# A change to a kernel

A Trainium2 kernel in raw Bass. Each change is traced through the code before it is run; then its result is given, and at the end why.

## The inputs

From the reference program:

~~~python
kernel_name = 'mk_adj_preln_d2_adj_256_403b32'
_drawn_inputs = setup_inputs
def setup_inputs(seed: int = 0):
    np.random.seed(seed)
    _w = jnp.asarray
    def _rec_inputs():
        import jax
        import jax.numpy as jnp
        _gk = jax.random.key(seed)
        x = -0.0005146 + 1 * jax.random.normal(jax.random.fold_in(_gk, 1), (8, 2048, 256), jnp.float32)
        _a = jax.random.bernoulli(jax.random.fold_in(_gk, 2), 0.015625, (8, 2048, 2048))
        _a = jnp.logical_or(_a, jnp.swapaxes(_a, -1, -2))
        _a = jnp.logical_or(_a, jnp.eye(2048, dtype=bool))
        adj = _a.astype(jnp.int32)
        return x, adj
    x, adj = _rec_inputs()
    def _L0_gnn_setup():
        import jax, jax.numpy as jnp
        import numpy as np
        B, N, C, OUT, S = (4, 2048, 256, 256, 25)
        DENSITY = 0.008
        key = jax.random.key(seed)
        kA, kX, kW = jax.random.split(key, 3)
        A = jax.random.bernoulli(kA, DENSITY, (B, N, N)).astype(jnp.int32)
        X = jax.random.normal(kX, (B, N, C), dtype=jnp.float32)
        W = jax.random.normal(kW, (2 * C, OUT), dtype=jnp.float32) * np.float32(1.0 / np.sqrt(2 * C))
        b = jnp.zeros((OUT,), dtype=jnp.float32)
        return {'A': A, 'X': X, 'W': W, 'b': b}
    _L0_gnn_all = _L0_gnn_setup()
    _L0_gnn_in = {k: v for k, v in _L0_gnn_all.items() if k in ('W', 'b', )}
    del _L0_gnn_all
    def _L1_gnn_setup():
        import jax, jax.numpy as jnp
        import numpy as np
        NEG_INF = -1000000000000.0
        ALPHA = 0.2
        key = jax.random.key(seed)
        k1, k2, k3, k4, k5 = jax.random.split(key, 5)
        B, N, Cin, Cout = (8, 2048, 256, 256)
        x = jax.random.normal(k1, (B, N, Cin), dtype=jnp.float32)
        mask = jax.random.randint(k2, (B, N, N), 0, 2, dtype=jnp.int32)
        W = jax.random.normal(k3, (Cout, Cin), dtype=jnp.float32) * Cin ** (-0.5)
        a = jax.random.normal(k4, (2, Cout), dtype=jnp.float32) * Cout ** (-0.5)
        bias = jax.random.normal(k5, (Cout,), dtype=jnp.float32)
        return {'x': x, 'mask': mask, 'W': W, 'a': a, 'bias': bias}
    _L1_gnn_all = _L1_gnn_setup()
    _L1_gnn_in = {k: v for k, v in _L1_gnn_all.items() if k in ('W', 'a', 'bias', )}
    del _L1_gnn_all
    return {
        "x": x,
        "adj": adj,
        "L0_gnn_W": _L0_gnn_in["W"],
        "L0_gnn_b": _L0_gnn_in["b"],
        "L1_gnn_W": _L1_gnn_in["W"],
        "L1_gnn_a": _L1_gnn_in["a"],
        "L1_gnn_bias": _L1_gnn_in["bias"],
    }
def setup_inputs(seed=0):
    import zlib
    import numpy as np
    out = dict(_drawn_inputs(seed))
    spreads = {'L0_gnn_b': (0.0, 0.1)}
    factors = {'L1_gnn_a': 2.941}
    for name, (base, spread) in spreads.items():
        noise = np.random.default_rng([zlib.crc32(name.encode()), seed]).standard_normal(out[name].shape)
        drawn = base * np.exp(spread * noise) if base else spread * noise
        out[name] = jnp.asarray(drawn.astype(out[name].dtype))
    for name, factor in factors.items():
        out[name] = (out[name] * factor).astype(out[name].dtype)
    return out
~~~

## The kernel

This version passes the check below. Parts that the changes do not touch are left out, as marked.

~~~python
from contextlib import ExitStack
import numpy as np
import concourse.bass as bass
from concourse import mybir
ALU = mybir.AluOpType
ACT = mybir.ActivationFunctionType
AX = mybir.AxisListType
BF16 = mybir.dt.bfloat16
F32 = mybir.dt.float32
I32 = mybir.dt.int32
P = 128
B, N, C = 8, 2048, 256
S = 25
T = 4
QR = T * P
ROWS = B * N
QUADS = ROWS // QR
QB = N // QR
NJ = N // P
LAG = QB
AHEAD = QB + 1
TRING = 2 * QB
RING = 2 * QB
GB = 8
NG = N // GB
TOP = 32
HW = C + 4
KC = C // P
EPS = 1e-5
SLOPE = 0.2
BIG = float(2 ** 40)
RISE = 1.0 - SLOPE
FAR = float(2 ** 60)
LONE = BIG - float(np.float32(RISE)) * FAR
PADKEY = -1000.0
BR = N + 1
SW = S
WORD = 2.0 ** 15
TOP_WORD = 2.0 ** 23
C_ID, C_BASE, C_J, C_POW, C_CODE = 0, P, P + NG, P + NG + GB, P + NG + 2 * GB
C_HOT = C_CODE + QUADS
C_ALL = C_HOT + TRING // QB * NJ
HOT_TILES = (1, 3)
HOT = 2
HOT_BUFS = 4
STEPS = {
    "index": (-1, QUADS - 2),
    "load_index": (0, QUADS - 3),
    "table": (0, QUADS - 1 - AHEAD),
    "table_rows": (1, QUADS - AHEAD),
    "gather": (0, QUADS - 2),
    "project": (1, QUADS - 2),
    "attend": (LAG, QUADS - 2),
    "attended": (LAG + 1, QUADS - 2),
}
LAST = QUADS - 1
KNOWN = (QB - 1) * (T // 2)
TASKS = [(a, 0, NJ // 2) for a in (LAST - 5, LAST - 4)]
TASKS += [(a, 0, KNOWN) for a in (LAST - 3, LAST - 2, LAST - 1)]
TASKS += [(a, KNOWN, NJ // 2 - KNOWN) for a in (LAST - 3, LAST - 2, LAST - 1)]
TASKS += [(LAST, 0, NJ // 2)]
FINISHED = [LAST - 4, LAST - 3, LAST - 2, LAST - 1, LAST]
PROJECTED_AFTER = {1: LAST - 1, 4: LAST}
SCORES_AT = {(0, 6, 0): 1, (2, 3, 0): 3, (3, 3, 0): 4, (5, 0, 0): 6, (5, 1, 0): 7, (6, 1, 0): 8}
MAXIMA_AT = {(0, 6, 1): 1, (2, 3, 1): 3, (3, 3, 1): 4, (5, 0, 1): 6, (5, 1, 1): 7, (6, 1, 1): 8}
TURNED_AT = {(0, 2, 1): (LAST - 1, 1), (1, 0, 0): (LAST - 1, 2), (1, 3, 0): (LAST - 1, 3),
             (2, 0, 1): (LAST, 1), (3, 0, 0): (LAST, 2), (4, 0, 0): (LAST, 3)}
LAYER0_AT = {(0, 3, 0): (LAST - 1, 1), (1, 0, 1): (LAST - 1, 2), (1, 3, 1): (LAST - 1, 3),
             (2, 1, 0): (LAST, 1), (3, 0, 1): (LAST, 2), (4, 0, 1): (LAST, 3)}
CODES_AT = {(1, 1, 0): 1}
MASKS_AT = {(0, 0): 0, (0, 1): 1}
HOMES = [0, 1, 2, 3, 0, 2, 3, 0, 2]
RESCALED_AT = {(5, 0): 0, (6, 0): 1, (6, 1): 2}
TASK_AT = [NJ // 2 * (LAST - 5) + sum(n for _, _, n in TASKS[:k]) for k in range(len(TASKS))]
def shape_constants():
    c = np.zeros((P, C_ALL), np.float32)
    c[:, C_ID:C_ID + P] = np.eye(P)
    c[:, C_BASE:C_BASE + NG] = TOP_WORD + (NG - 1 - np.arange(NG)) * WORD + (2.0 ** GB - 1)
    c[:, C_J:C_J + GB] = np.arange(GB) + (TOP_WORD / WORD - 1) * GB
    c[:, C_POW:C_POW + GB] = 2.0 ** np.arange(GB)
    for q in range(QUADS):
        c[:, C_CODE + q] = BR * (q // QB % (TRING // QB)) + N + 0.25
    for b in range(TRING // QB):
        for k in range(NJ):
            c[:, C_HOT + b * NJ + k] = BR * b + QR * (k // T) + T * np.arange(P) + k % T
    return c
class Uses:
    def __init__(self, **per_step):
        self.per_step = per_step
        self.n = 0
    def start(self, s, lo):
        self.n = 0
        for kind, uses in self.per_step.items():
            first, last = STEPS[kind]
            if lo > last:
                self.n = self.n + uses * (last - first + 1)
            elif lo >= first:
                self.n = self.n + (s - first) * uses
    def next(self):
        self.n = self.n + 1
        return self.n
class Count:
    def __init__(self, done=0):
        self.k = done
    def next(self):
        self.k += 1
        return self.k
def bank1_uses():
    return Uses(attend=2, gather=T, project=1)
def bank2_uses():
    return Uses(gather=T, index=2)
def two_layers(nc, x, adj, w0, b0, w1, a1, bias1, consts, out, table, xmid, nmask):
    rows = lambda ap: ap.rearrange("b n c -> (b n) c")
    x_r, adj_r, out_r = rows(x), rows(adj), rows(out)
    quad = lambda ap, q: ap[bass.ds(q * QR, QR), :].rearrange("(p t) c -> p t c", t=T)
    tile = lambda ap, q, t: quad(ap, q)[:, t, :]
    table_quad = lambda r: table[bass.ds(r * QR + r // QB, QR), :].rearrange("(p t) c -> p t c", t=T)
    with ExitStack() as ctx:
        def sb(name, shape, dt):
            return ctx.enter_context(nc.sbuf_tensor(name, shape, dt))
        def psum(name, shape, dt):
            return ctx.enter_context(nc.psum_tensor(name, shape, dt))
        def sem(name):
            return ctx.enter_context(nc.semaphore(name))
# ... lines 125 to 157 left out
        bits = sb("bits", [P, 2 * NG], I32)
# ... lines 159 to 244 left out
        hot_made, hot_used = sem("hot_made"), sem("hot_used")
# ... lines 246 to 249 left out
        b2_full, b2_free = sem("b2_full"), sem("b2_free")
        ix_step = sem("ix_step")
# ... lines 252 to 281 left out
        block = ctx.enter_context(nc.Block())
        def is_hot(s, t):
            return s < LAST - 1 and t in HOT_TILES
        def hot_before(s, t):
            return len(HOT_TILES) * min(s, LAST - 1) + (sum(u < t for u in HOT_TILES) if s < LAST - 1 else 0)
        def landed(s, t):
            tiles = [(r, u) for r in range(s + 1) for u in (t % 2, t % 2 + 2) if (r, u) <= (s, t)]
            return sum(S - HOT if is_hot(r, u) else S for r, u in tiles)
        def schedule(step):
            for s in range(0, LAST - 1):
                step(s, s, {kind for kind, (first, last) in STEPS.items() if first <= s <= last})
# ... lines 293 to 310 left out
            def store_table(q):
                sp.wait_ge(h_made, T * (q - QB) + T)
                sp.nop(nofuse=True)
                sp.dma_start(table_quad(q % TRING), x_ln[:, :, :]).then_inc(table_out, 16)
            def load_x_ln(q):
                sp.wait_ge(table_out, 16 * (q - QB))
                sp.nop(nofuse=True)
                sp.dma_start(x_ln[:, :, :], quad(x_r, q)).then_inc(xln_in, 16)
            def load_adj(q, t):
                if not (isinstance(q, int) and q == 0 and t < 2):
                    sp.wait_ge(nm_made, T * q + t - 1)
                    sp.nop(nofuse=True)
                sp.dma_start(adj_i[:, t % 2, :], tile(adj_r, q, t)).then_inc(adj_in[t % 2], 16)
            def turned_masks(a, c):
                if c > 1:
                    sp.wait_ge(pen_made, NJ * a + 2 * c - 2)
                    sp.nop(nofuse=True)
                for t in range(T):
                    sp.dma_start_transpose(nm_c[:, c % 2, :, t * P:(t + 1) * P],
                                           nm_q[:, t, 2 * c * P:2 * (c + 1) * P]).then_inc(nm_c_in[c % 2], 16)
# ... lines 331 to 399 left out
            def load_mask(q, arrived, uses):
                for u in range(2):
                    sp.wait_ge(nm_out[u], 16 * 2 * (q + 1))
                for ready, count in uses:
                    sp.wait_ge(ready, count)
                sp.dma_start(nm_of[q], quad(nmask, q)).then_inc(arrived, 16)
            def attended(a):
                n = LAST - 4 + FINISHED.index(a)
                sp.wait_ge(out_made, n + 2)
                sp.dma_start(quad(out_r, a), o_q[:, :, :]).then_inc(out_out, 16)
                sp.wait_ge(out_out, 16 * (n + 1))
            def load_rows(s):
                sp.dma_start(x_q[:, :, :], quad(x_r, s)).then_inc(x_in, 16)
            def store_xmid(s):
                sp.wait_ge(x1_made, T * s + T)
                sp.dma_start(quad(xmid, s), x1_q[:, :, :]).then_inc(x1_out, 16)
                sp.wait_ge(x1_out, 16 * (s + 1))
# ... lines 417 to 508 left out
        def _(act):
# ... lines 510 to 516 left out
            def setup_weights():
# ... lines 518 to 531 left out
                ins.then_inc(set_act, 1)
            def index_masks(q, pair, first, places=(0, 1)):
                for u in places:
                    t = 2 * pair + u
                    act.wait_ge(adj_in[u], 16 * (2 * q + pair + 1))
                    if not (first and pair == 0):
                        act.wait_ge(nm_out[u], 16 * (2 * q + pair))
                        act.wait_ge(packed, 2 * q + pair)
                    by_tile = adj_i[:, u, :].rearrange("p (q r t) -> p q t r", q=QB, t=T)
                    nc.scalar.activation(nm_t[:, u, :].rearrange("p (q t r) -> p q t r", q=QB, t=T), by_tile,
# ... lines 542 to 546 left out
            def normalise(q, first_col, src, dst, ready, made):
                act.wait_ge(ready, q + 1)
                for t in range(T):
                    c = first_col + t
                    nc.scalar.activation(dst[:, t, :], src[:, t, :], ACT.Relu, bias=shift[:, c:c + 1],
                                         scale=rstd[:, c:c + 1]).then_inc(made, 1)
            def project(q, normalised=h2_q, between=lambda: None):
                normalise(q, T, x1_q, normalised, ln2_ready, h2_made)
                act.wait_ge(proj_pe, 2 * q + 1)
                nc.scalar.activation(h2_t[:, :, :], acc[:, 0:KC, :], ACT.Copy).then_inc(h2t_made, 1)
                between()
                act.wait_ge(b1_full, b1.next())
                nc.scalar.activation(a2_all[:, bass.ds((q % RING) * QR, QR)], bank1[:, :], ACT.Copy
                                     ).then_inc(b1_free, 1)
            def hidden(q):
                act.wait_ge(proj_pe, 2 * q + 2)
                nc.scalar.activation(hid[:, bass.ds((q % RING) * T, T), 1:C + 3], acc[:, :, 0:C + 2], ACT.Copy
                                     ).then_inc(hid_made, 1)
            def leaky(h, j, row, rises):
                act.wait_ge(wgt_made, h + 1)
                nc.scalar.activation(pen[:, j % 2, :], row, ACT.Relu, bias=rises[:, j:j + 1], scale=RISE
                                     ).then_inc(lin_made, 1)
            def weights(h, j, slopes):
                act.wait_ge(wgt_used, h + 1)
                act.wait_ge(pen_made, h + 1)
                nc.scalar.activation(wgt_part(j), pen[:, j % 2, :], ACT.Exp, bias=slopes[:, j:j + 1]
                                     ).then_inc(wgt_made, 1)
            def rising_part(a, j):
                c = j // 2
                act.wait_ge(nm_c_in[c % 2], 16 * T * (NJ // 4 * a + c // 2 + 1))
                leaky(NJ * a + j, j, a1_b[:, :], a2_rise)
            def chunk(a, c):
                for j in (2 * c, 2 * c + 1):
                    weights(NJ * a + j, j, a2_slope)
                    if j + 2 < NJ:
                        rising_part(a, j + 2)
            def row_scores(to):
                act.wait_ge(b1_full, b1.next())
                nc.scalar.activation(to, bank1[:, :], ACT.Copy).then_inc(b1_free, 1)
            def row_maxima(to, read=lambda: None):
                act.wait_ge(b1_full, b1.next())
                read()
                nc.scalar.activation(to, bank1_b[0:3, 0:QR], ACT.Copy).then_inc(b1_free, 1)
            def maxima_read():
                act.sem_inc(rows_read, 1)
            def task_part(k, i):
                if k == 0:
                    rising_part(TASKS[0][0], i)
                    return
                rises = rise_last if k > 1 else a2_rise
                j = 2 * TASKS[k][1] + i
                leaky(2 * TASK_AT[k] + i, j, a1_rows[k], rises)
            def task_starts(k, i):
                if i == 0:
                    act.wait_ge(b1_free, b1.n + 1)
                    if k == 2:
                        act.wait_ge(cols_made, 1)
                task_part(k, i)
            def rescaling(i):
                act.wait_ge(dist_made, i + 1)
                nc.scalar.activation(scale_p[:, i, :], scale_p[:, i, :], ACT.Exp).then_inc(scale_made, 1)
# ... lines 608 to 655 left out
            def hot_widened(s, t):
                if not is_hot(s, t):
                    return
                act.wait_ge(idx_ready, 2 * s + t // 2 + 1)
                nc.scalar.activation(hot_idx_w[:, t % 2, :, :], idx[:, t, S - HOT:S].unsqueeze(2).to_broadcast([P, HOT, P]), ACT.Copy
                                     ).then_inc(hot_wide, 1)
            def hot_row_copy(s, t):
                if not is_hot(s, t):
                    return
                n = hot_before(s, t)
                act.wait_ge(hot_turned, n + 1)
                nc.scalar.activation(agg[:, t % 2, :], highest[:, 0:HOT * P], ACT.Copy).then_inc(hot_rows, 1)
                act.wait_ge(hot_rows, 2 * n + 1)
                nc.scalar.activation(highest[:, :].rearrange("p (t m) -> p t m", t=T),
                                     ident.unsqueeze(1).to_broadcast([P, T, P]), ACT.Copy, scale=0.0
                                     ).then_inc(hot_rows, 1)
            def cat_copy():
                act.wait_ge(b1_full, b1.next())
                nc.scalar.activation(cat_t, bank1[:, :], ACT.Copy).then_inc(b1_free, 1)
# ... lines 675 to 677 left out
                def attended(c):
                    if "attend" in stages:
                        chunk(a, c)
                def gathered(t):
                    if "gather" in stages:
                        cat_copy()
                        if t + 1 < T:
                            hot_row_copy(s, t + 1)
                        if t + 2 < T:
                            hot_widened(s, t + 2)
# ... lines 688 to 722 left out
            BIG_B = big_c[:, :]
# ... lines 724 to 736 left out
        def _(dve):
# ... lines 738 to 747 left out
            dve.sem_inc(agg_made, 2)
            dve.sem_inc(b2_free, 1)
            dve.sem_inc(out_made, 1)
            def statistics(cols, sources, ready, arrived=lambda c: None):
                lo, hi = cols
                chain, cnt = ln_step, Count()
# ... lines 754 to 762 left out
                v, y, n = var[:, lo:hi], rstd[:, lo:hi], nwt[:, lo:hi]
                nc.vector.tensor_scalar(v, mv[:, lo:hi, 1], EPS, None, ALU.add).then_inc(chain, 1)
                dve.wait_ge(chain, cnt.next())
                nc.vector.tensor_scalar(rsq_i[:, lo:hi], v.bitcast(I32), 1, None, ALU.arith_shift_right
                                        ).then_inc(chain, 1)
                dve.wait_ge(chain, cnt.next())
# ... lines 769 to 781 left out
            def bias_parts():
                cnt = Count()
                dve.wait_ge(bias_in, 96)
                for r in range(3):
                    nc.vector.tensor_copy(bias_p[:, :], bias_3[:, :]).then_inc(bias_step, 1)
                    dve.wait_ge(bias_step, cnt.next())
                    if r == 0:
                        nc.vector.tensor_scalar(bias_rows[:, :], bias_p[:, :], cst[0:3, 0:1], None, ALU.mult
                                                ).then_inc(bias_step, 1)
                    else:
# ... lines 792 to 800 left out
            def table_alone():
                dve.wait_ge(xln_in, 16)
                dve.wait_ge(first_made, NJ)
                statistics((0, T), [(t, x_ln[:, t, :]) for t in range(T)], ln1_ready)
            def statistics_of_step(s, stages):
                dve.wait_ge(x1_made, T * s + T)
                if "table" in stages:
                    dve.wait_ge(xln_in, 16 * (s + 2))
                    cols, src = (0, 2 * T), [(t, x_ln[:, t, :]) for t in range(T)]
                else:
                    cols, src = (T, 2 * T), []
                src = src + [(T + t, x1_q[:, t, :]) for t in range(T)]
                statistics(cols, src, ln2_ready)
                if "table" in stages:
                    dve.wait_ge(ln2_ready, s + 1)
                    dve.sem_inc(ln1_ready, 1)
            def top_rounds(src, ix_n, between=lambda r: None):
                for r in range(TOP // 8):
                    seen = []
                    for u in range(2):
                        if r > 0:
                            dve.wait_ge(ix_step, gone[u])
                        nc.vector.max(top[:, u, 8 * r:8 * r + 8], src[:, u, :]).then_inc(ix_step, 1)
                        seen.append(ix_n.next())
                    gone = []
                    if r < TOP // 8 - 1:
                        for u in range(2):
                            dve.wait_ge(ix_step, seen[u])
                            nc.vector.match_replace(src[:, u, :], top[:, u, 8 * r:8 * r + 8], src[:, u, :], PADKEY
                                                    ).then_inc(ix_step, 1)
                            gone.append(ix_n.next())
                        between(r)
                dve.wait_ge(ix_step, seen[1])
            def index_words(q, pair):
                words = bank1[:, :].rearrange("p (u g) -> p u g", u=2)
                b2.next()
                dve.wait_ge(packed, 2 * q + pair + 1)
                base = word_base.unsqueeze(1).to_broadcast([P, 2, NG])
                nc.vector.scalar_tensor_tensor(key2[:, :, :], words, -(2.0 ** GB - 1.5), base, ALU.is_gt, ALU.mult
                                               ).then_inc(ix_step, 1)
                dve.wait_ge(ix_step, 1)
                nc.vector.tensor_tensor(key[:, :, :], key2[:, :, :], words, ALU.add).then_inc(b2_free, 1)
                nc.vector.tensor_copy(code[:, :], cst[:, bass.ds(q + C_CODE, 1)]).then_inc(ix_step, 1)
            def index_rounds(ix_n, between, first=lambda r: None, second=lambda r: None):
                dve.wait_ge(ix_step, 2)
                top_rounds(key, ix_n, first)
                words = TOP + SW
                picked = top[:, :, :].rearrange("p u k -> p (u k)")[:, 0:words].unsqueeze(2)
                picked_i = picked.bitcast(I32).to_broadcast([P, words, GB])
                picked = picked.to_broadcast([P, words, GB])
                powers = pow_i[:, :].unsqueeze(1).to_broadcast([P, words, GB])
                place = cst[:, C_J:C_J + GB].unsqueeze(1).to_broadcast([P, words, GB])
                flat = lambda x: x.rearrange("p u g -> p (u g)")[:, 0:words * GB]
                by_word = lambda x: x.rearrange("p (k j) -> p k j", j=GB)
                nc.vector.tensor_tensor(by_word(bits[:, 0:words * GB]), picked_i, powers,
                                        ALU.bitwise_and).then_inc(ix_step, 1)
                ix_n.next()
                nc.vector.scalar_tensor_tensor(by_word(flat(key2[:, :, :])), picked, GB / WORD, place,
                                               ALU.mult, ALU.subtract).then_inc(ix_step, 1)
                dve.wait_ge(ix_step, ix_n.next())
                nc.vector.scalar_tensor_tensor(flat(key[:, :, :]), bits[:, 0:words * GB], 0.0, flat(key2[:, :, :]),
                                               ALU.is_gt, ALU.mult).then_inc(ix_step, 1)
                between()
                dve.wait_ge(ix_step, ix_n.next())
                top_rounds(key[:, :, 0:SW * GB], ix_n, second)
            def index_write(pair, ix_n):
                nc.vector.tensor_scalar(idx[:, 2 * pair:2 * pair + 2, :], top[:, :, :], -1.0, code[:, 0:1],
                                        ALU.mult, ALU.add).then_inc(idx_ready, 1)
                dve.sem_clear(ix_step)
            def index_rest(pair, between):
                ix_n = Count(2)
                index_rounds(ix_n, between)
                index_write(pair, ix_n)
            def hot_rows_made(s, t, groups=range(NJ // HOT_BUFS)):
                if not is_hot(s, t):
                    return
                n = hot_before(s, t)
                for k in [HOT_BUFS * g + i for g in groups for i in range(HOT_BUFS)]:
                    if k == 0:
                        dve.wait_ge(hot_rows, 2 * n + 1)
                    if k >= HOT_BUFS:
                        dve.wait_ge(hot_used, NJ * n + k - HOT_BUFS + 1)
                    col = C_HOT + s // QB % (TRING // QB) * NJ + k
                    nc.vector.tensor_scalar(hot_bufs[k % HOT_BUFS], agg[:, t % 2, :], cst[:, col:col + 1], None, ALU.is_equal
                                            ).then_inc(hot_made, 1)
            def maximum(s, t):
                dve.wait_ge(near_in[t % 2], 16 * landed(s, t))
                rows = near[:, t % 2 * S:, :]
                pairs = [rows[:, k:k + 2, :].rearrange("p a c -> p (a c)") for k in range(0, S - HOT - 1, 2)]
                if is_hot(s, t):
                    dve.wait_ge(hot_used, NJ * (hot_before(s, t) + 1))
                elif t % 2 == 0:
                    pairs.append(rows[:, S - HOT:S, :].rearrange("p a c -> p (a c)"))
                else:
                    pairs.append(tab[:, 0:HOT, :].rearrange("p a c -> p (a c)"))
                mx_n = Count()
                if is_hot(s, t):
                    nc.vector.tensor_tensor(highest[:, :], pairs[0], highest[:, :], ALU.max).then_inc(mx_step, 1)
                    others = pairs[1:]
                else:
                    nc.vector.tensor_tensor(highest[:, :], pairs[0], pairs[1], ALU.max).then_inc(mx_step, 1)
                    others = pairs[2:]
                for pair in others:
                    dve.wait_ge(mx_step, mx_n.next())
                    nc.vector.tensor_tensor(highest[:, :], pair, highest[:, :], ALU.max).then_inc(mx_step, 1)
                dve.wait_ge(mx_step, mx_n.next())
                nc.vector.tensor_tensor(agg[:, t % 2, :], rows[:, S - HOT - 1, :], highest[:, 0:C], ALU.max
                                        ).then_inc(mx_step, 1)
                dve.wait_ge(mx_step, mx_n.next())
                nc.vector.tensor_tensor(agg[:, t % 2, :], agg[:, t % 2, :], highest[:, C:2 * C], ALU.max).then_inc(agg_made, 1)
                dve.sem_clear(mx_step)
            def residual0(s, t, lo):
                if t == 0:
                    dve.wait_ge(x_in, 16 * (s + 1))
                    dve.wait_ge(h_in, 16 * QB * (s // QB + 1))
                    if lo > 0:
                        dve.wait_ge(h2_made, T * s)
                b2.next()
                dve.wait_ge(b2_full, T * s + t + 1)
                nc.vector.scalar_tensor_tensor(x1_q[:, t, :], bank1[:, 0:C], 0.0, x_q[:, t, :], ALU.max, ALU.add
                                               ).then_inc(b2_free, 1)
                dve.wait_ge(b2_free, b2.n + 1)
                dve.sem_inc(x1_made, 1)
            def largest(scores, non_edges, scratch, tiles, as_n, to=amax):
                for t in tiles:
                    nc.vector.tensor_tensor_reduce(
                        out=scratch, in0=scores, in1=non_edges[:, t, :], scale=1.0,
                        scalar=-3.0e38, op0=ALU.subtract, op1=ALU.max, accum_out=to[:, t:t + 1]
                        ).then_inc(as_step, 1)
                    dve.wait_ge(as_step, as_n.next())
            def column_scores(a, lo=0, hi=NJ, slopes=a2_slope, rises=a2_rise):
                batch = (a % RING) // QB
                scores = hid[:, bass.ds(batch * NJ + lo, hi - lo), C + 2]
                nc.vector.tensor_scalar(slopes[:, lo:hi], scores, SLOPE, None, ALU.mult)
                return nc.vector.tensor_scalar(rises[:, lo:hi], scores, RISE, None, ALU.mult)
            def attend_setup(a, lo):
                as_n = Count()
                dve.wait_ge(nm_in, 16 * (a + 1))
                dve.wait_ge(a2_made, a + 1)
                dve.nop(nofuse=True)
                for t in range(T):
                    largest(a2_row, nm_q, junk, (t,), as_n)
                    hot_rows_made(a + LAG, 1, (t,))
                dve.wait_ge(hid_made, a + LAG)
                column_scores(a)
                row_setup(a, diag, as_n, lambda: None)
            def row_setup(a, diagonals, as_n, between, amax=amax[:, :], nmax=nmax[:, :]):
                nc.vector.tensor_copy(a1_c[:, :], hid[:, bass.ds((a % RING) * T, T), C + 1]).then_inc(as_step, 1)
                as_n.next()
                nc.vector.tensor_scalar(lone[:, :], amax, -BIG / 2, None, ALU.is_lt).then_inc(as_step, 1)
                lone_n = as_n.next()
                nc.vector.scalar_tensor_tensor(cmax[:, :], amax, -BIG / 2, amax, ALU.is_ge, ALU.mult
# ... lines 953 to 961 left out
                nc.vector.tensor_tensor(rest[:, :], a1_c[:, :], cmax[:, :], ALU.add).then_inc(as_step, 1)
                between()
                dve.wait_ge(as_step, as_n.next())
                nc.vector.scalar_tensor_tensor(rmax[:, :], rest[:, :], SLOPE, rest[:, :], ALU.mult, ALU.max
# ... lines 966 to 980 left out
                dve.sem_clear(as_step)
            def attend_end(a, k=None):
                af_n = Count()
                h = NJ * (a + 1) if k is None else 2 * (TASK_AT[k] + TASKS[k][2])
# ... lines 985 to 997 left out
            def keep_part(k):
                i = TASKS[k][0] - (LAST - 3)
                dve.wait_ge(wgt_used, 2 * (TASK_AT[k] + TASKS[k][2]) + 4)
                nc.vector.tensor_copy(sum_p[:, i, :], acc[:, :, 0])
                nc.vector.tensor_copy(part[TASKS[k][0]][:, :, :], acc[:, :, 1:C + 1]).then_inc(acc_read, 1)
# ... lines 1003 to 1028 left out
            def last_quads():
# ... lines 1030 to 1032 left out
                def largest_known(a, tiles, as_n):
                    largest(a2_of(a)[:, 0:n0], nm_of[a][:, :, 0:n0], junk_last[:, 0:n0], tiles, as_n,
                            amax_q[:, a - first, :])
                def largest_all(a, as_n):
                    largest(a2_of(a)[:, n0:N], nm_of[a][:, :, n0:N], junk_last[:, n0:N], range(T), as_n, rest)
                    so_far = amax_q[:, a - first, :]
                    nc.vector.tensor_tensor(so_far, so_far, rest[:, :], ALU.max).then_inc(as_step, 1)
                    dve.wait_ge(as_step, as_n.next())
                def setup(k, as_n, between=lambda: None, nmax=nmax[:, :]):
                    a = TASKS[k][0]
                    dve.wait_ge(rows_read, k - 1)
                    row_setup(a, diagonals, as_n, between, amax_q[:, a - first, :], nmax)
                def distance(i):
                    dist = scale_p[:, i, :]
                    nc.vector.tensor_tensor(dist, nmax[:, :], nmax_p[:, i, :], ALU.subtract).then_inc(af_step, 1)
                    dve.wait_ge(af_step, 1)
                    nc.vector.scalar_tensor_tensor(dist, dist, -1.0, dist, ALU.mult, ALU.min).then_inc(dist_made, 1)
                    dve.sem_clear(af_step)
                def selection_pauses():
                    residual0(LAST - 1, 1, LAST - 1)
                    as_n = Count()
                    dve.wait_ge(nm_adj_in, 16)
                    dve.wait_ge(pen_made, NJ * (LAST - 5) + 2)
                    largest(a2_of(LAST - 4), nm_of[LAST - 4], junk, range(T), as_n)
                    row_setup(LAST - 4, diag, as_n, lambda: None)
                    maximum(LAST - 1, 2)
                def selection_ends():
                    residual0(LAST - 1, 3, LAST - 1)
                    statistics_of_step(LAST - 1, ())
# ... lines 1062 to 1065 left out
                index_words(LAST, 0)
                index_rest(0, selection_pauses)
                attend_end(LAST - 5)
                residual0(LAST - 1, 2, LAST - 1)
                index_words(LAST, 1)
                maximum(LAST - 1, 3)
                index_rest(1, selection_ends)
                maximum(LAST, 0)
                attend_end(LAST - 4, 1)
# ... lines 1075 to 1080 left out
                dve.wait_ge(a2_made, LAST - 3)
                largest_known(first, range(T), as_n)
                dve.wait_ge(hid_made, LAST)
                column_scores(first, 0, 2 * KNOWN, slope_last, rise_last).then_inc(cols_made, 1)
                setup(2, as_n, nmax=nmax_p[:, 0, :])
                residual0(LAST, 0, LAST)
# ... lines 1087 to 1089 left out
                dve.wait_ge(nm_adj_in, 32)
                largest_known(first + 1, range(T), as_n)
                setup(3, as_n, nmax=nmax_p[:, 1, :])
                maximum(LAST, 2)
# ... lines 1094 to 1096 left out
                dve.wait_ge(nm_near_in[0], 16)
                largest_known(first + 2, range(T), as_n)
                setup(4, as_n, nmax=nmax_p[:, 2, :])
                maximum(LAST, 3)
# ... lines 1101 to 1107 left out
                dve.wait_ge(a2_made, LAST - 2)
                largest_all(first, as_n)
                dve.wait_ge(hid_made, QUADS)
                column_scores(first, 2 * KNOWN, NJ, slope_last, rise_last)
                setup(5, as_n)
                distance(0)
                as_n = Count()
                largest_all(first + 1, as_n)
                setup(6, as_n)
                distance(1)
                as_n = Count()
                largest_all(first + 2, as_n)
                setup(7, as_n)
                distance(2)
                as_n = Count()
                largest_all(LAST, as_n)
                join_parts(5)
                setup(8, as_n)
                join_parts(6)
                join_parts(7)
                attend_end(LAST, 8)
            def step(s, lo, stages):
                b2.start(s, lo)
                a = s - LAG
                def gathered(t):
                    if "gather" in stages:
                        maximum(s, t)
                def finished(t):
                    if "gather" in stages:
                        residual0(s, t, lo)
                def selected(pair, between):
                    if "index" in stages:
                        index_words(s + 1, pair)
                        index_rest(pair, between)
                    else:
                        between()
                def third_tile():
                    finished(1)
                    gathered(2)
                gathered(0)
                if "attend" in stages:
                    attend_setup(a, lo)
                elif "gather" in stages:
                    hot_rows_made(s, 1)
                finished(0)
                gathered(1)
                selected(0, third_tile)
                finished(2)
                if "index" in stages:
                    index_words(s + 1, 1)
                if "gather" in stages:
                    dve.wait_ge(b2_free, b2.n + 1)
                    hot_rows_made(s, 3)
                gathered(3)
                if "index" in stages:
                    index_rest(1, lambda: finished(3))
                else:
                    finished(3)
                if "attend" in stages:
                    attend_end(a)
                if "gather" in stages:
                    statistics_of_step(s, stages)
            b2.start(-1, -1)
            statistics((0, NJ), [(t, x_first[:, t, :]) for t in range(NJ)], first_ready,
                       lambda c: dve.wait_ge(first_in[c // T], 16))
            index_words(0, 0)
            index_rest(0, lambda: None)
            table_alone()
            bias_parts()
            index_words(0, 1)
            index_rest(1, lambda: None)
            dve.wait_ge(zero_out, 16 * (TRING // QB))
            schedule(step)
            b2.start(LAST - 1, LAST - 1)
            last_quads()
        @block.tensor
        def _(pe):
            b1, b2 = bank1_uses(), bank2_uses()
            def bank_free():
                pe.wait_ge(b1_free, b1.n + 1)
                pe.wait_ge(b2_free, b2.n + 1)
            def setup_weights():
                bank_free()
# ... lines 1191 to 1213 left out
                pe.sem_inc(wgt_used, 4)
            def index_prep(q, pair):
                pe.wait_ge(nm_made, T * q + 2 * pair + 2)
                bank_free()
                b2.next()
                members = nm_t[:, :, :].rearrange("p u (q t g h) -> p (u q) t g h", q=QB, t=T, h=GB // T)
                words = bank1[:, :].rearrange("p (b g) -> p b g", b=2 * QB)
                for k in range(GB):
                    mm = nc.tensor.matmul(words, bit_w[:, k, :], members[:, :, k % T, :, k // T],
                                          start=(k == 0), stop=(k == GB - 1))
                mm.then_inc(packed, 1)
            def layer0(s, t):
                layer0_turned(s, t)
                layer0_product(s, t)
            def hot_turned_index(s, t):
                if not is_hot(s, t):
                    return
                pe.wait_ge(hot_wide, hot_before(s, t) + 1)
                pe.wait_ge(agg_made, T * s + t + 2)
                for i in range(HOT):
                    mm = nc.tensor.matmul(highest[:, i * P:(i + 1) * P], hot_idx_w[:, t % 2, i, :], ident, start=True, stop=True)
                mm.then_inc(hot_turned, 1)
            def hot_products(s, t):
                if not is_hot(s, t):
                    return
                n = hot_before(s, t)
                pe.wait_ge(hot_rows, 2 * n + 2)
                for k in range(NJ):
                    pe.wait_ge(hot_made, NJ * n + k + 1)
                    for i in range(HOT):
                        mm = nc.tensor.matmul(highest[:, i * C:(i + 1) * C], hot_bufs[k % HOT_BUFS][:, i * P:(i + 1) * P],
                                              tab[:, k, :], start=False, stop=(k == NJ - 1), skip_group_check=True)
                    mm.then_inc(hot_used, 1)
            def layer0_turned(s, t):
                if t == 0:
                    pe.wait_ge(h_in, 16 * QB * (s // QB + 1))
                pe.wait_ge(agg_made, T * s + t + 3)
                bank_free()
                b1.next()
                for k in range(KC):
                    nc.tensor.transpose(bank1[:, k * P:(k + 1) * P], tab[:, s % QB * T + t, k * P:(k + 1) * P], ident)
                for k in range(KC):
                    mm = nc.tensor.transpose(bank1[:, (KC + k) * P:(KC + k + 1) * P], agg[:, t % 2, k * P:(k + 1) * P],
                                             ident)
                mm.then_inc(b1_full, 1)
            def layer0_product(s, t):
                pe.wait_ge(b1_free, b1.n + 1)
                b2.next()
                for k in range(2 * KC):
                    nc.tensor.matmul(bank1[:, 0:C], cat_t[:, k * P:(k + 1) * P], w0_sb[:, k, :],
                                     start=(k == 0), stop=False)
                nc.tensor.matmul(bank1[:, 0:C], ones_b[:, :], bias_rows[:, 0:C], start=False, stop=True
                                 ).then_inc(b2_full, 1)
            def project(q, normalised=h2_q, before=lambda: None, after=lambda: None):
                pe.wait_ge(h2_made, T * q + T)
                for k in range(KC):
# ... lines 1270 to 1289 left out
            def row_scores(n, diagonals):
                pe.wait_ge(diag_made, n + 1)
                bank_free()
                b1.next()
                nc.tensor.matmul(bank1[:, :], ones_f[:, :], diagonals, start=True, stop=True).then_inc(b1_full, 1)
            def row_maxima(n):
                pe.wait_ge(m_made, n + 1)
                bank_free()
                b1.next()
                for t in range(T):
                    mm = nc.tensor.transpose(bank1_b[0:3, t * P:(t + 1) * P], m_c[:, t, :], ident_b[:, :])
                mm.then_inc(b1_full, 1)
            def penalty(h, j, maxima, non_edges):
                i = j % 2
                pe.wait_ge(lin_made, h + 1)
                nc.tensor.matmul(pen[:, i, :], ones_b[:, :], maxima, start=False, stop=False, skip_group_check=True)
                for t in range(T):
                    mm = nc.tensor.matmul(pen[:, i, t * P:(t + 1) * P], non_edges[:, t, j * P:(j + 1) * P],
                                          neg_ident[:, :], start=False, stop=(t == T - 1), skip_group_check=True)
                mm.then_inc(pen_made, 1)
            def penalty_turned(a, j):
                i = j % 2
                pe.wait_ge(lin_made, NJ * a + j + 1)
                nc.tensor.matmul(pen[:, i, :], ones_b[:, :], m_r[:, :], start=False, stop=False, skip_group_check=True)
                nc.tensor.matmul(pen[:, i, :], neg_ident[:, :], nm_c[:, j // 2 % 2, i, :], start=False, stop=True,
                                 skip_group_check=True).then_inc(pen_made, 1)
            def products(a, j, first, last):
                batch = (a % RING) // QB
                for t in range(T):
                    mm = nc.tensor.matmul(
                        acc[:, t, 0:C + 1], wgt_part(j)[:, t * P:(t + 1) * P],
                        hid[:, bass.ds(batch * NJ + j, 1), 0:C + 1].rearrange("p a c -> p (a c)"),
                        start=first, stop=last, skip_group_check=True)
                mm.then_inc(wgt_used, 1)
            def attend_setup(a):
                row_scores(a, lin[:, 0, :])
                row_maxima(a)
                pe.wait_ge(b1_free, b1.n + 1)
                for j in range(2):
                    penalty_turned(a, j)
            def chunk(a, c):
                for j in (2 * c, 2 * c + 1):
                    pe.wait_ge(wgt_made, NJ * a + j + 3)
                    if j == 0:
                        pe.wait_ge(out_made, a + 1)
                    products(a, j, j == 0, j == NJ - 1)
                    if j + 2 < NJ:
                        penalty_turned(a, j + 2)
            def last_quads():
                setups = LAST - 5
                def task_part(k, i):
                    if k == 0:
                        penalty_turned(TASKS[0][0], i)
                        return
                    penalty(2 * TASK_AT[k] + i, 2 * TASKS[k][1] + i, m_rows[k], nm_of[TASKS[k][0]])
                def task_starts(k, i):
                    if i == 0:
                        pe.wait_ge(b1_free, b1.n + 1)
                    task_part(k, i)
                def accumulators_free(k):
                    if k == 0:
                        pe.wait_ge(out_made, LAST - 4)
                    elif k == 1:
                        pe.wait_ge(out_made, LAST - 3)
                    elif k - 1 in PROJECTED_AFTER:
                        pe.wait_ge(hid_made, PROJECTED_AFTER[k - 1] + 1)
                    else:
                        pe.wait_ge(acc_read, k - 1)
# ... lines 1358 to 1364 left out
                for k in range(len(TASKS)):
                    a, first, count = TASKS[k]
                    for c in range(count):
                        for i in range(2):
                            pe.wait_ge(wgt_made, 2 * (TASK_AT[k] + c) + i + 3)
                            if (c, i) == (0, 0):
                                accumulators_free(k)
                            products(a, 2 * (first + c) + i, (c, i) == (0, 0), (c, i) == (count - 1, 1))
                            if c + 1 < count:
                                task_part(k, 2 * (c + 1) + i)
# ... lines 1375 to 1387 left out
                    if k in PROJECTED_AFTER:
                        q = PROJECTED_AFTER[k]
                        pe.wait_ge(acc_read, k)
                        project(q, normalised_of[q])
                        row_scores(setups + k + 1, diag_last)
                        row_maxima(setups + k + 1)
                        if q < LAST:
                            layer0(LAST, 0)
                        task_starts(k + 1, 0)
                        task_starts(k + 1, 1)
            def step(s, lo, stages):
                b1.start(s, lo)
                b2.start(s, lo)
                a = s - LAG
                def gathered(t):
                    if "gather" in stages:
                        layer0_turned(s, t)
                        if t + 1 < T:
                            hot_turned_index(s, t + 1)
                        layer0_product(s, t)
                if "project" in stages:
                    project(s - 1)
                gathered(0)
                if "gather" in stages:
                    hot_products(s, 1)
                if "attend" in stages:
                    attend_setup(a)
                if "index" in stages:
                    index_prep(s + 1, 0)
                gathered(1)
                for c in range(8):
                    if "attend" in stages:
                        chunk(a, c)
                    if c == 3:
                        gathered(2)
                    if "index" in stages and c == 3:
                        index_prep(s + 1, 1)
                    if "gather" in stages and c == 3:
                        hot_products(s, 3)
                    if c == 7:
                        gathered(3)
            b1.start(-1, -1)
            b2.start(-1, -1)
            pe.wait_ge(set_act, 1)
            index_prep(0, 0)
            index_prep(0, 1)
            setup_weights()
            schedule(step)
            b1.start(LAST - 1, LAST - 1)
            b2.start(LAST - 1, LAST - 1)
            last_quads()
_INS = ["x", "adj", "L0_gnn_W", "L0_gnn_b", "L1_gnn_W", "L1_gnn_a", "L1_gnn_bias"]
def kernel(**inputs):
    import concourse.bacc as _bacc
    from concourse.bass_utils import run_bass_kernel_spmd as _run
    nc = _bacc.Bacc("TRN2", target_bir_lowering=False, num_devices=1, dynamic_dma_scratch_size=8192)
    arrays, args = {}, []
    laid_out = [(name, np.ascontiguousarray(inputs[name])) for name in _INS] + [("consts", shape_constants())]
    for name, a in laid_out:
        arrays[f"in_{name}_dram"] = a
        args.append(nc.dram_tensor(f"in_{name}_dram", a.shape, mybir.dt.from_np(a.dtype), kind="ExternalInput").ap())
    out = nc.dram_tensor("out_0_dram", (B, N, C), F32, kind="ExternalOutput").ap()
    table = nc.dram_tensor("table_dram", (TRING // QB * BR, C), F32, kind="Internal").ap()
    xmid = nc.dram_tensor("xmid_dram", (ROWS, C), F32, kind="Internal").ap()
    nmask = nc.dram_tensor("nmask_dram", (ROWS, N), BF16, kind="Internal").ap()
# ... lines 1453 to 1456 left out
~~~

## The check

Each version is built for the chip and then run in the instruction-level simulator with its race detector on. The run must end, and the outputs must be finite and agree with the reference within bounds. A version can fail by a data race, a semaphore race, a deadlock, NaN or inf, wrong values, a read of memory that it has not written, or a refusal by the build. The simulator fills memory that was never written with NaN and refuses most reads of bytes that still belong to an earlier tile.

## Change 1, to the kernel above

~~~diff
--- before.py
+++ after.py
@@ -40,7 +40,7 @@
 C_ID, C_BASE, C_J, C_POW, C_CODE = 0, P, P + NG, P + NG + GB, P + NG + 2 * GB
 C_HOT = C_CODE + QUADS
 C_ALL = C_HOT + TRING // QB * NJ
-HOT_TILES = (1, 3)
+HOT_TILES = (1, 2, 3)
 HOT = 2
 HOT_BUFS = 4
 STEPS = {
@@ -841,9 +841,10 @@
                 dve.wait_ge(ix_step, 1)
                 nc.vector.tensor_tensor(key[:, :, :], key2[:, :, :], words, ALU.add).then_inc(b2_free, 1)
                 nc.vector.tensor_copy(code[:, :], cst[:, bass.ds(q + C_CODE, 1)]).then_inc(ix_step, 1)
-            def index_rounds(ix_n, between, first=lambda r: None, second=lambda r: None):
+            def index_rounds(ix_n, between, first=lambda r: None, second=lambda r: None, bits_free=lambda: None):
                 dve.wait_ge(ix_step, 2)
                 top_rounds(key, ix_n, first)
+                bits_free()
                 words = TOP + SW
                 picked = top[:, :, :].rearrange("p u k -> p (u k)")[:, 0:words].unsqueeze(2)
                 picked_i = picked.bitcast(I32).to_broadcast([P, words, GB])
@@ -867,9 +868,9 @@
                 nc.vector.tensor_scalar(idx[:, 2 * pair:2 * pair + 2, :], top[:, :, :], -1.0, code[:, 0:1],
                                         ALU.mult, ALU.add).then_inc(idx_ready, 1)
                 dve.sem_clear(ix_step)
-            def index_rest(pair, between):
+            def index_rest(pair, between, first=lambda r: None, bits_free=lambda: None):
                 ix_n = Count(2)
-                index_rounds(ix_n, between)
+                index_rounds(ix_n, between, first, bits_free=bits_free)
                 index_write(pair, ix_n)
             def hot_rows_made(s, t, groups=range(NJ // HOT_BUFS)):
                 if not is_hot(s, t):
@@ -883,6 +884,9 @@
                     col = C_HOT + s // QB % (TRING // QB) * NJ + k
                     nc.vector.tensor_scalar(hot_bufs[k % HOT_BUFS], agg[:, t % 2, :], cst[:, col:col + 1], None, ALU.is_equal
                                             ).then_inc(hot_made, 1)
+            def hot_rows_used(s, t):
+                if is_hot(s, t):
+                    dve.wait_ge(hot_used, NJ * (hot_before(s, t) + 1))
             def maximum(s, t):
                 dve.wait_ge(near_in[t % 2], 16 * landed(s, t))
                 rows = near[:, t % 2 * S:, :]
@@ -1138,7 +1142,9 @@
                 def selected(pair, between):
                     if "index" in stages:
                         index_words(s + 1, pair)
-                        index_rest(pair, between)
+                        dve.wait_ge(b2_free, b2.n + 1)
+                        hot_rows_made(s, 2, (0,))
+                        index_rest(pair, between, lambda r: hot_rows_made(s, 2, (r + 1,)), lambda: hot_rows_used(s, 2))
                     else:
                         between()
                 def third_tile():
@@ -1415,6 +1421,8 @@
                 if "index" in stages:
                     index_prep(s + 1, 0)
                 gathered(1)
+                if "gather" in stages:
+                    hot_products(s, 2)
                 for c in range(8):
                     if "attend" in stages:
                         chunk(a, c)
~~~

### Trace

1. The diff, hunk by hunk.
- `HOT_TILES = (1, 2, 3)`: alters `is_hot`, `hot_before`, `landed`, and so counts on `hot_wide`, `hot_turned`, `hot_rows`, `hot_made`, `hot_used`, `near_in[0]`.
- `index_rounds` gains `bits_free()` after the first `top_rounds`, before `bits` and `key2` are written.
- `index_rest` passes `first` and `bits_free` on.
- `hot_rows_used` waits on `hot_used`.
- `selected` waits on `b2_free`, then makes group 0 of tile 2; groups 1 to 3 go between the rounds.
- The tensor queue gets `hot_products(s, 2)` after `gathered(1)`; it touches `highest`, `tab` and `hot_bufs`.

2. Counts. `hot_before(s, t)` is now 3s for t=1, 3s+1 for t=2, 3s+2 for t=3. For s=0 these are 0, 1, 2; for s=15, 45, 46, 47; for s=29 (the last, since `is_hot` wants s < 30) 87, 88, 89. At s=30 it returns 90 and nothing is hot. The producers and consumers shown all derive n from this one function, so a tile that emits all its parts keeps the counts dense.

3. Does every part of tile 2 get emitted exactly once? The scalar queue: `gathered(0)` calls `hot_widened(s, 2)` through `t + 2`, and `gathered(1)` calls `hot_row_copy(s, 2)` through `t + 1`. The tensor queue: `gathered(1)` calls `hot_turned_index(s, 2)`, then the new `hot_products(s, 2)`. The vector queue: group 0 in `selected`, then `between(r)` for r=0,1,2 since `r < TOP // 8 - 1` with TOP//8 = 4, giving groups 1,2,3. NJ//HOT_BUFS = 4, so k = 0..15 is covered. `selected` is called only with pair 0; pair 1 uses `index_rest(1, ...)` with defaults. If "index" were absent the tile would be skipped, but index covers s up to QUADS-2 = 30 and the schedule ends at 29. Each part appears once.

4. Index buffers. `hot_idx_w[:, t % 2]`: slot 1 for tile 1, slot 0 for tile 2, slot 1 for tile 3. `hot_widened(s, 3)` follows `hot_row_copy(s, 2)`, which follows the tile 1 copy that waited for `hot_turned`; slot 1 is read out by then. Slot 0 was last read as an index buffer by tile 2 of the step before, also waited for. For tile 2 the wait is `idx_ready >= 2s+2`; the prologue supplies 2 for s=0, and each step adds two. `idx[:, 2:4]` is rewritten only in `index_rest(1)`, after `maximum(s, 3)` has waited for `hot_used`, which follows both widenings. That closes.

5. `agg[:, 0, :]` for tile 2. Could the index copy overwrite tile 0's maximum before its transpose? `hot_turned_index(s, 2)` comes after `layer0_turned(s, 0)` on the tensor queue, and the Trainium skill (TensorE page) states that matmuls complete in program order; in addition `cat_copy` of tile 0 waited for its `b1_full`. The copy waits `hot_turned >= n+1`. Group 0 waits `hot_rows >= 2n+1`: at s=0, 3, where tile 1 left 2. `maximum(s, 2)` rewrites agg slot 0 only after `hot_used >= NJ*(n+1)`, by which time all sixteen compares have finished.

6. `highest`. The tensor engine turns tile 2's indices after `agg_made >= 4s+4`; with 2 to start and one per maximum, 4s+4 is reached by `maximum(s, 1)`, the last reader. The scalar engine copies columns 0:256, waits for its own copy, zeroes the bank, and raises `hot_rows` to 2n+2. `hot_products` waits for that before accumulating with `start=False`. Onto zeros, set and clear written-bits give the same sum, as the Trainium skill (PSUM page) states. `maximum(s, 2)` reads after sixteen `hot_used`; `hot_turned_index(s, 3)` waits `agg_made >= 4s+5`, which that maximum supplies. No two engines meet in the bank.

7. `hot_bufs`. Its declaration is left out, so its aliases cannot be listed; the name `bits_free` suggests it shares storage with `bits`. Group 0 has no `hot_used` wait of its own, but `maximum(s, 1)` waited for all of tile 1. Later groups wait `NJ*n + k - 3`. Tile 3's first group follows `maximum(s, 2)`. If `bits` or `key2` is the home: the old `key2` reader ends before the new `b2_free` wait passes (the add carries that increment), the old `bits` reader ended in the earlier round's `ix_step` wait, and new writes to both come after `hot_rows_used`. The rounds meanwhile touch only `key` and `top`; tile 3 was already made while `key` was live, so `key` is not a home.

8. Does the early wait close a cycle? The vector queue now blocks inside the rounds on tile 2. The chain: `hot_made` group 0 needs the scalar copy, which needs `hot_turned`, which the tensor engine issues in `gathered(1)`. Its `bank_free` needs the `b2_free` from `index_words(s+1, 0)`, issued before the block. `layer0_product(s, 1)` needs only the scalar `cat_copy`. Then `hot_products(s, 2)` meets groups 0 to 3 alternately: group 1 waits for `hot_used` of k=0..3, already releasable. `finished(1)` waits for nothing beyond the same prefix, and no product of `hot_products(s, 2)` waits for `finished(1)`.

9. Could the scalar queue be stuck before `gathered(1)`? Its step body is left out in part. Before the change, `finished(1)` already needed its `cat_copy(1)`, and the vector queue between `index_words` and that point raises only `ix_step`, `idx_ready` coming later. So no signal it could need has moved behind the new wait. The attention chunks on the tensor queue come later and are not needed by tile 2.

10. Rounds with interleaved work. `hot_rows_made` raises `hot_made`, never `ix_step`, so `gone` and `seen` keep their counts, and `index_rounds` still enters at `ix_step` 2. `b2.n` is not advanced by the new wait; it equals the wait used before tile 3.

11. Gathers. `maximum(s, 2)` waits `16 * landed(s, 2)`, with 23 per hot tile: at s=0, 25 + 23 = 48, or 768. The gather code is left out; tile 1 and tile 3 already shorten their gathers through the same scheme, but that it uses `is_hot` is not visible. The maximum reads rows 0..22 plus `highest`, so no ungathered row is touched.

12. Weighing. No fault is found in printed lines. The riskiest new access is the tile 2 one-hot writes during pair 0's selection, closed by the `b2_free` wait ahead and `hot_rows_used` behind. What remains are unseen aliases and the unseen gather loop. The forecast is a pass.

Verdict before the run: it passes the check (chance of passing: 83 in 100).

### Result

The version passed the check. It also gave the right result on a Trainium2 chip.

## Why change 1 passed

A near version failed with a data race:

~~~text
RaceCondition: Single-core race (core 0)
WRITE(bits) without proper synchronization with prior op READ(bits) which is PE instruction #115, but this WRITE is only synchronized with PE instructions through #114.
Prior Instruction I-32641 :  PE Matmult wait:S[hot_made]>=29 out=[dt.float32@highest_set:[[512, 128], [1, 256]]] in=[dt.float32@tab_set+3072:[[4096, 128], [1, 256]], dt.float32@bits_set:[[512, 128], [1, 128]]] start_tensor_calc=False stop_tensor_calc=False tile_size=(128, 128) tile_position=(0, 0) 
[cut]
~~~

From that version to this one:

~~~diff
--- before.py
+++ after.py
@@ -842,7 +842,8 @@
                 nc.vector.tensor_tensor(key[:, :, :], key2[:, :, :], words, ALU.add).then_inc(b2_free, 1)
                 nc.vector.tensor_copy(code[:, :], cst[:, bass.ds(q + C_CODE, 1)]).then_inc(ix_step, 1)
-            def index_rounds(ix_n, between, first=lambda r: None, second=lambda r: None):
+            def index_rounds(ix_n, between, first=lambda r: None, second=lambda r: None, bits_free=lambda: None):
                 dve.wait_ge(ix_step, 2)
                 top_rounds(key, ix_n, first)
+                bits_free()
                 words = TOP + SW
                 picked = top[:, :, :].rearrange("p u k -> p (u k)")[:, 0:words].unsqueeze(2)
@@ -868,7 +869,7 @@
                                         ALU.mult, ALU.add).then_inc(idx_ready, 1)
                 dve.sem_clear(ix_step)
-            def index_rest(pair, between, first=lambda r: None):
+            def index_rest(pair, between, first=lambda r: None, bits_free=lambda: None):
                 ix_n = Count(2)
-                index_rounds(ix_n, between, first)
+                index_rounds(ix_n, between, first, bits_free=bits_free)
                 index_write(pair, ix_n)
             def hot_rows_made(s, t, groups=range(NJ // HOT_BUFS)):
@@ -884,4 +885,7 @@
                     nc.vector.tensor_scalar(hot_bufs[k % HOT_BUFS], agg[:, t % 2, :], cst[:, col:col + 1], None, ALU.is_equal
                                             ).then_inc(hot_made, 1)
+            def hot_rows_used(s, t):
+                if is_hot(s, t):
+                    dve.wait_ge(hot_used, NJ * (hot_before(s, t) + 1))
             def maximum(s, t):
                 dve.wait_ge(near_in[t % 2], 16 * landed(s, t))
@@ -1141,5 +1145,5 @@
                         dve.wait_ge(b2_free, b2.n + 1)
                         hot_rows_made(s, 2, (0,))
-                        index_rest(pair, between, lambda r: hot_rows_made(s, 2, (r + 1,)))
+                        index_rest(pair, between, lambda r: hot_rows_made(s, 2, (r + 1,)), lambda: hot_rows_used(s, 2))
                     else:
                         between()
~~~

The weak place is the storage of the one-hot buffers. The near version's message names a tensor-engine matmul waiting on `S[hot_made]>=29` and reading `bits_set` `[[512, 128], [1, 128]]`, so at least one of `hot_bufs` lies in `bits`. The tile 2 rows are made before and between the first selection rounds, and right after them `index_rounds` writes `bits` with the `ALU.bitwise_and` instruction.

In the near version, `hot_rows_made` waits only for use of the buffer four back: before k=15 it waits `NJ * n + 12`. The last four products may still be reading. With n=1 at s=0, 29 is k=12, i.e. `hot_bufs[0]`; its use raises `hot_used` to 29, while the last wait asked for 28. The cut message does not print the writer, but it is likely that `bitwise_and` write.

This version calls `bits_free()` after `top_rounds(key, ix_n, first)`, which runs `dve.wait_ge(hot_used, NJ * (hot_before(s, t) + 1))`, 32 for n=1. The rule comes from the code and the message: an overwrite has to be ordered after the read, here by a wait for the increment of the reader or of a later matmul; a wait for an earlier one does not cover it. Tiles 1 and 3 have `maximum`'s wait on the same count before the next `bits` write. The version gave the right result on the chip.

The trace in hindsight. The forecast was right. Step 7 decided it: `bits_free` "suggests it shares storage with `bits`", and new writes "come after `hot_rows_used`". The message confirms the alias it could only guess at.

Step 2's counts are right: `hot_before` gives 87, 88, 89 at s=29 and 90 for every t at s=30, where nothing is hot. Step 10's "it equals the wait used before tile 3" holds for the expression only: by then `finished(1)`, `finished(2)` and `index_words(s + 1, 1)` have raised `b2.n` by three, so the two waits ask for different counts.

Step 7 rests on the left-out `hot_bufs` declaration, step 9 on the left-out scalar `step` body, step 11 on the left-out gather loop. The pass settles those doubts for the simulator, and the chip run gave the right result.

To carry over. When work that uses a ring of borrowed buffers is moved between phases of another routine, check that the routine's next write to the lender waits for the last use of every slot, since the ring's own wait covers only the use one ring length back.
